# Moving the low-part split of the second-to-last expert slot from GpSimd to VectorE at the kernel's tail

A Trainium2 kernel in raw Bass, reviewed for correctness before it was run.

## The reference

~~~python
import numpy as np
import jax
import jax.numpy as jnp
def _softmax(x, axis=-1):
    return jax.nn.softmax(x, axis=axis)
def _gelu(x):
    return jax.nn.gelu(x, approximate=True)
def _silu(x):
    return jax.nn.silu(x)
def _sigmoid(x):
    return jax.nn.sigmoid(x)
def _layernorm(x, axis=-1, eps=1e-05):
    m = jnp.mean(x, axis=axis, keepdims=True)
    v = jnp.var(x, axis=axis, keepdims=True)
    return (x - m) / jnp.sqrt(v + eps)
def _scatter_add(tgt, idx, src, axis=0):
    return tgt.at[idx].add(src)
def _segment_sum(src, seg, n):
    return jax.ops.segment_sum(src, seg, n)
kernel_name = 'mk_metaformer_d1_conv_nchw256_r2_0886f8'
def setup_inputs(seed: int=0):
    np.random.seed(seed)
    _w = jnp.asarray
    def _rec_inputs():
        import jax
        import jax.numpy as jnp
        _gk = jax.random.key(seed)
        x = -0.0003929 + 0.9999 * jax.random.normal(jax.random.fold_in(_gk, 1), (16, 128, 32, 32), jnp.float32)
        return x
    x = _rec_inputs()
    def _L0_conv_setup():
        import jax, jax.numpy as jnp
        import numpy as np
        NUM_HEADS = 8
        HEAD_DIM = 32
        LATENT = NUM_HEADS * HEAD_DIM
        IN_CH = 128
        key = jax.random.key(seed)
        k1, k2, k3, k4 = jax.random.split(key, 4)
        b, c, h, w = (16, IN_CH, 32, 32)
        net = jax.random.normal(k1, (b, c, h, w), dtype=jnp.float32)
        w_qkv = jax.random.normal(k2, (3 * LATENT, c), dtype=jnp.float32) / np.sqrt(c)
        w_out = jax.random.normal(k3, (c, LATENT), dtype=jnp.float32) / np.sqrt(LATENT)
        b_out = jax.random.normal(k4, (c,), dtype=jnp.float32) * 0.01
        return {'net': net, 'w_qkv': w_qkv, 'w_out': w_out, 'b_out': b_out}
    _L0_conv_all = _L0_conv_setup()
    _L0_conv_in = {k: v for k, v in _L0_conv_all.items() if k in ('w_qkv', 'w_out', 'b_out')}
    del _L0_conv_all
    def _L0_ffn_setup():
        import jax, jax.numpy as jnp
        import numpy as np
        BN_EPS = 0.001
        def _bn(h, g, b, m, v):
            return g * (h - m) * jax.lax.rsqrt(v + BN_EPS) + b
        key = jax.random.key(seed)
        ks = jax.random.split(key, 8)
        B, F, Df = (128, 32, 128)
        E, H, D = (8, 128, 128)
        s1 = 1.0 / np.sqrt(Df)
        s2 = 1.0 / np.sqrt(H)
        return {'x': jax.random.normal(ks[0], (B, F, Df), jnp.float32), 'Wr': jax.random.normal(ks[1], (Df, E), jnp.float32) * s1, 'br': jnp.zeros((E,), jnp.float32), 'W1': jax.random.normal(ks[2], (E, Df, H), jnp.float32) * s1, 'b1': jnp.zeros((E, H), jnp.float32), 'g1': jnp.ones((E, H), jnp.float32), 'be1': jnp.zeros((E, H), jnp.float32), 'm1': jnp.zeros((E, H), jnp.float32), 'v1': jnp.ones((E, H), jnp.float32), 'W2': jax.random.normal(ks[3], (E, H, H), jnp.float32) * s2, 'b2': jnp.zeros((E, H), jnp.float32), 'g2': jnp.ones((E, H), jnp.float32), 'be2': jnp.zeros((E, H), jnp.float32), 'm2': jnp.zeros((E, H), jnp.float32), 'v2': jnp.ones((E, H), jnp.float32), 'Wo': jax.random.normal(ks[4], (E, H, D), jnp.float32) * s2, 'bo': jnp.zeros((E, D), jnp.float32)}
    _L0_ffn_all = _L0_ffn_setup()
    _L0_ffn_in = {k: v for k, v in _L0_ffn_all.items() if k in ('Wr', 'br', 'W1', 'b1', 'g1', 'be1', 'm1', 'v1', 'W2', 'b2', 'g2', 'be2', 'm2', 'v2', 'Wo', 'bo')}
    del _L0_ffn_all
    return {'x': x, 'L0_conv_w_qkv': _L0_conv_in['w_qkv'], 'L0_conv_w_out': _L0_conv_in['w_out'], 'L0_conv_b_out': _L0_conv_in['b_out'], 'L0_ffn_Wr': _L0_ffn_in['Wr'], 'L0_ffn_br': _L0_ffn_in['br'], 'L0_ffn_W1': _L0_ffn_in['W1'], 'L0_ffn_b1': _L0_ffn_in['b1'], 'L0_ffn_g1': _L0_ffn_in['g1'], 'L0_ffn_be1': _L0_ffn_in['be1'], 'L0_ffn_m1': _L0_ffn_in['m1'], 'L0_ffn_v1': _L0_ffn_in['v1'], 'L0_ffn_W2': _L0_ffn_in['W2'], 'L0_ffn_b2': _L0_ffn_in['b2'], 'L0_ffn_g2': _L0_ffn_in['g2'], 'L0_ffn_be2': _L0_ffn_in['be2'], 'L0_ffn_m2': _L0_ffn_in['m2'], 'L0_ffn_v2': _L0_ffn_in['v2'], 'L0_ffn_Wo': _L0_ffn_in['Wo'], 'L0_ffn_bo': _L0_ffn_in['bo']}
def reference(x, L0_conv_w_qkv, L0_conv_w_out, L0_conv_b_out, L0_ffn_Wr, L0_ffn_br, L0_ffn_W1, L0_ffn_b1, L0_ffn_g1, L0_ffn_be1, L0_ffn_m1, L0_ffn_v1, L0_ffn_W2, L0_ffn_b2, L0_ffn_g2, L0_ffn_be2, L0_ffn_m2, L0_ffn_v2, L0_ffn_Wo, L0_ffn_bo):
    import jax
    import jax.numpy as jnp
    def _L0_conv_ref(net, w_qkv, w_out, b_out):
        import jax, jax.numpy as jnp
        import numpy as np
        NUM_HEADS = 8
        HEAD_DIM = 32
        LATENT = NUM_HEADS * HEAD_DIM
        IN_CH = 128
        b, c, h, w = net.shape
        n = h * w
        qkv = jnp.einsum('bchw,oc->bohw', net, w_qkv).reshape(b, 3, NUM_HEADS, HEAD_DIM, n)
        q, k, v = (qkv[:, 0], qkv[:, 1], qkv[:, 2])
        k = jax.nn.softmax(k, axis=-1)
        context = jnp.einsum('bhdn,bhen->bhde', k, v)
        out = jnp.einsum('bhde,bhdn->bhen', context, q)
        out = out.reshape(b, LATENT, h, w)
        out = jnp.einsum('blhw,cl->bchw', out, w_out) + b_out[None, :, None, None]
        return out
    def _L0_ffn_ref(x, Wr, br, W1, b1, g1, be1, m1, v1, W2, b2, g2, be2, m2, v2, Wo, bo):
        import jax, jax.numpy as jnp
        import numpy as np
        BN_EPS = 0.001
        def _bn(h, g, b, m, v):
            return g * (h - m) * jax.lax.rsqrt(v + BN_EPS) + b
        feat = jnp.mean(x, axis=0)
        w = jax.nn.softmax(feat @ Wr + br, axis=-1)
        h = jnp.einsum('bfd,edh->bfeh', x, W1) + b1
        h = jax.nn.relu(_bn(h, g1, be1, m1, v1))
        h = jnp.einsum('bfeh,ehk->bfek', h, W2) + b2
        h = jax.nn.relu(_bn(h, g2, be2, m2, v2))
        y = jnp.einsum('bfeh,ehd->bfed', h, Wo) + bo
        return jnp.einsum('bfed,fe->bfd', y, w)
    def _gn(v, G=32, eps=1e-05):
        B_, C_, H_, W_ = v.shape
        g = v.reshape(B_, G, C_ // G, H_, W_)
        m = jnp.mean(g, axis=(2, 3, 4), keepdims=True)
        s = jnp.var(g, axis=(2, 3, 4), keepdims=True)
        return ((g - m) / jnp.sqrt(s + eps)).reshape(v.shape)
    def _ln_c(v, eps=1e-06):
        m = jnp.mean(v, axis=1, keepdims=True)
        s = jnp.var(v, axis=1, keepdims=True)
        return (v - m) / jnp.sqrt(s + eps)
    def _ln_t(v, eps=1e-05):
        m = jnp.mean(v, axis=-1, keepdims=True)
        s = jnp.var(v, axis=-1, keepdims=True)
        return (v - m) / jnp.sqrt(s + eps)
    def _to_tokens(v):
        B_, C_, H_, W_ = v.shape
        return v.reshape(B_, C_, H_ * W_).transpose(0, 2, 1)
    def _from_tokens(t, like):
        B_, C_, H_, W_ = like.shape
        return t.transpose(0, 2, 1).reshape(B_, C_, H_, W_)
    x = x + _L0_conv_ref(_ln_c(x), L0_conv_w_qkv, L0_conv_w_out, L0_conv_b_out)
    t = _to_tokens(x)
    t = t + _L0_ffn_ref(_ln_t(t), L0_ffn_Wr, L0_ffn_br, L0_ffn_W1, L0_ffn_b1, L0_ffn_g1, L0_ffn_be1, L0_ffn_m1, L0_ffn_v1, L0_ffn_W2, L0_ffn_b2, L0_ffn_g2, L0_ffn_be2, L0_ffn_m2, L0_ffn_v2, L0_ffn_Wo, L0_ffn_bo)
    x = _from_tokens(t, x)
    return x
_drawn_inputs = setup_inputs
def setup_inputs(seed=0):
    import zlib
    import numpy as np
    out = dict(_drawn_inputs(seed))
    spreads = {'L0_ffn_br': (0.0, 0.305),
     'L0_ffn_b1': (0.0, 0.482),
     'L0_ffn_g1': (1.0, 0.2),
     'L0_ffn_be1': (0.0, 0.5),
     'L0_ffn_m1': (0.0, 0.474),
     'L0_ffn_v1': (1.0, 0.6),
     'L0_ffn_b2': (0.0, 0.349),
     'L0_ffn_g2': (1.0, 0.2),
     'L0_ffn_be2': (0.0, 0.369),
     'L0_ffn_m2': (0.0, 0.357),
     'L0_ffn_v2': (1.0, 0.6),
     'L0_ffn_bo': (0.0, 0.1)}
    factors = {'L0_conv_b_out': 6.122}
    for name, (base, spread) in spreads.items():
        noise = np.random.default_rng([zlib.crc32(name.encode()), seed]).standard_normal(out[name].shape)
        drawn = base * np.exp(spread * noise) if base else spread * noise
        out[name] = jnp.asarray(drawn.astype(out[name].dtype))
    for name, factor in factors.items():
        out[name] = (out[name] * factor).astype(out[name].dtype)
    return out
~~~

## The kernel before

This version passed the check below.

Parts that the change does not touch are left out, as marked.

~~~python
from contextlib import ExitStack
import numpy as np
import concourse.bass as bass
from concourse import mybir
F32 = mybir.dt.float32
F32R = mybir.dt.float32r
ALU = mybir.AluOpType
ACT = mybir.ActivationFunctionType
AX = mybir.AxisListType
IMAGES, C, SIDE = 16, 128, 32
PIXELS = SIDE * SIDE
CHUNKS = PIXELS // 128
HEADS, HEAD_DIM = 8, 32
LATENT = HEADS * HEAD_DIM
EXPERTS, HIDDEN = 8, 128
BANK = 512
LN_C_EPS, LN_T_EPS, BN_EPS = 1e-6, 1e-5, 1e-3
G1, V1, B1, M1, BE1, G2, V2, B2, M2, BE2 = range(10)
S1, T1, S2 = range(3)
MINUS_HALF, BN_EPS_K, ONE_C, MINUS_ONE = range(4)
CONSTANTS = {MINUS_HALF: -0.5, BN_EPS_K: BN_EPS, ONE_C: 1.0 / C, MINUS_ONE: -1.0}
TWO_MEAN, DIFFERENCE, SQUARES, BETWEEN, MINUS_MEAN, WITHIN, VARIANCE = range(7)
SHIFT, RSTD = range(2)
# ... lines 24 to 29 left out
def metaformer_kernel(nc, x, w_qkv, w_out, b_out, Wr, br, W1, W2, Wo, small, bo, ident_in, heads_in, out):
    SLOTS = IMAGES * EXPERTS
    L3_LAG = 4
    RING = 4
    BRIDGED = 6
    EARLY = 3
    ROUTER_AT = 24
    LAST_PIECES = [slice(0, BANK), slice(BANK, BANK + 256), slice(BANK + 256, PIXELS)]
    CONSTANTS_SET = 9 + len(CONSTANTS)
    x1_dram = nc.dram_tensor("x1_scratch", [IMAGES, C, PIXELS], F32, kind="Internal").ap()
    rows_dram = nc.dram_tensor("rows_scratch", [IMAGES + 4, 1, 3 * PIXELS], F32, kind="Internal").ap()
    route_dram = nc.dram_tensor("route_scratch", [EXPERTS, PIXELS], F32, kind="Internal").ap()
    with ExitStack() as ctx:
        def sb(name, shape, dt=F32):
            return ctx.enter_context(nc.sbuf_tensor(name, shape, dt))
        def sem(name):
            return ctx.enter_context(nc.semaphore(name))
        psum = ctx.enter_context(nc.psum_tensor("psum", [128, 8, BANK], F32))
# ... lines 48 to 151 left out
        SHARED = IMAGES - 4
# ... lines 153 to 179 left out
        h2_hi = [sb(f"h2_hi{p}", [HIDDEN, PIXELS], F32R) for p in range(2)] + xn_hi
        h2_lo = [sb(f"h2_lo{p}", [HIDDEN, PIXELS], F32R) for p in range(2)] + xn_lo
        x_in = [route_all[:, 6], route_all[:, 7], z2_early[0], z2_early[1]]
        x_tokens = [xT[:], as_tokens(4), xs_in[1][:].rearrange("p (n c) -> p n c", c=C), as_tokens(5)]
        x1_tokens = [x1T[:], w_raw[:, 2]]
        last_tokens, spare_norm = as_tokens(5), as_tokens(4)
        def rstd_rows(t):
            return xs_in[0][:] if isinstance(t, int) and t < 4 else w_raw[:, 0].rearrange("p e h -> p (e h)")
        by_head = feat_most[:].rearrange("p (j n) -> p j n", j=2)
        woutT = xs_in[0][:, 0:LATENT]
# ... lines 190 to 199 left out
        bias_done, bias_moved, feat_most_moved = sem("bias_done"), sem("bias_moved"), sem("feat_most_moved")
        l1_done, l2_done, l3_done = sem("l1_done"), sem("l2_done"), sem("l3_done")
        h1_hi_done, h1_lo_done, z2_moved = sem("h1_hi_done"), sem("h1_lo_done"), sem("z2_moved")
        t2_ready, wo_t2_done, bo_full_done = sem("t2_ready"), sem("wo_t2_done"), sem("bo_full_done")
        bo_copied, wr_scaled = sem("bo_copied"), sem("wr_scaled")
        shares_done, shares_moved, shares_turned = sem("shares_done"), sem("shares_moved"), sem("shares_turned")
        part_done = sem("part_done")
        h2w_done, h2_hi_done, h2_lo_done = sem("h2w_done"), sem("h2_hi_done"), sem("h2_lo_done")
        last_done, last_low_done = sem("last_done"), sem("last_low_done")
        xs_hi_done, xs_lo_done, x1_biased, out_done = sem("xs_hi_done"), sem("xs_lo_done"), sem("x1_biased"), sem("out_done")
        def slots(engine, slot, begin=BRIDGED):
            period = 2 * EXPERTS
            first = L3_LAG + EXPERTS
            for s in range(begin, first):
                slot(s, s, s // EXPERTS)
            trips = (SLOTS - first) // period - 1
            with engine.Fori(0, trips) as i:
                for k in range(first, first + period):
                    slot(period * i + k, k % period, 2 * i + k // EXPERTS)
            for s in range(first + trips * period, SLOTS + L3_LAG):
                slot(s, s % period, s // EXPERTS)
        def exists(s):
            return not isinstance(s, int) or 0 <= s < SLOTS
        block = ctx.enter_context(nc.Block())
        @block.sync
        def _(sp):
# ... lines 226 to 246 left out
            def step(t, r, s, n, a, c, f, d):
# ... lines 248 to 250 left out
                if a:
                    sp.wait_ge(rows_stored[p], stored_count(t, p))
                    wait(sp, x_scaled, t)
                    if at(t, 0):
                        sp.wait_ge(by_head_done, 1)
                    if not isinstance(t, int):
                        sp.wait_ge(w_split, 2)
                    sp.dma_start(rstd_rows(t), rows_dram[t, 0:1, PIXELS:2 * PIXELS].to_broadcast([128, PIXELS])).then_inc(r_loaded, 16)
                if not isinstance(t, int) or t >= 2:
                    sp.wait_ge(x1_stored[p], 8 * t - 8 * p)
                if not isinstance(t, int) or t + 4 < IMAGES:
                    sp.wait_ge(xn_lo_done, t + 1)
                    wait(sp, y_moved, t)
# ... lines 264 to 270 left out
                if at(t, IMAGES - 1):
# ... lines 272 to 274 left out
                    sp.dma_start(xs_in[1][:], x1_dram[1]).then_inc(xs_loaded[1], 16)
                if not isinstance(t, int) or t >= 2:
                    sp.wait_ge(x1t_done, t - 1)
                sp.dma_start(x_res[p][:], x[t]).then_inc(res_loaded[p], 16)
# ... lines 279 to 327 left out
        def _(pe):
            def step(t, r, s, n, a, c, f, d):
# ... lines 330 to 344 left out
                if f:
                    pe.wait_ge(x1_done, t - 1)
                    turn(p_chan, lambda n: x_res[p][:, 128 * n:128 * (n + 1)]).then_inc(x1t_done, 1)
                if s and not at(t, 0):
                    turn_x(t + 3, (r + 3) % 4, 2 * t + 1)
                if at(t, IMAGES - 1):
# ... lines 351 to 410 left out
            def turn_rows(t, k, bank):
                pe.wait_ge(ln_done, t + 3)
                wait(pe, rows_moved, t + 1)
                if bank is p_e and not at(t, -1):
                    pe.wait_ge(e_moved, 4 * t + 4)
                pe.transpose(bank[0:3 * CHUNKS, 384:512],
# ... lines 417 to 446 left out
            def k_half(t, p, j):
                half = slice(128 * j, 128 * (j + 1))
                if j == 0:
# ... lines 450 to 453 left out
                    else:
                        pe.wait_ge(xn_lo_done, t + 1)
                        pe.wait_ge(copy1_done, min(t + 3, IMAGES) if isinstance(t, int) else t + 3)
                if at(t, 0) and j == 1:
                    pe.wait_ge(by_head_moved, 1)
                for n in range(2):
                    px = slice(BANK * n, BANK * (n + 1))
                    if at(t, 0) and (j, n) == (0, 1):
                        pe.wait_ge(xn_lo_done, 1)
                    for w, xs in ((wkT_hi, xn_hi), (wkT_lo, xn_hi), (wkT_hi, xn_lo)):
                        mm = pe.matmul(k_out[j][:, px], w[:, half], xs[p][:, px],
                                       start=w is wkT_hi and xs is xn_hi, stop=xs is xn_lo)
                    mm.then_inc(k_done, 1)
            def turn_e(t, i):
# ... lines 468 to 478 left out
            def add_g(t, r, i):
                pe.wait_ge(e_moved, 4 * t + i + 1)
                if at(t, 0) and i == 0:
                    pe.wait_ge(bo_full_done, 1)
                for n in range(2):
# ... lines 484 to 488 left out
            def layer(dst, which, e, hi, lo, first, last):
                for w, part in ((w_hi, hi), (w_lo, hi), (w_hi, lo)):
                    for n in range(2):
                        px = slice(BANK * n, BANK * (n + 1))
                        mm = pe.matmul(dst[:, px], w[:, which, e, :], part[:, px],
                                       start=first and w is w_hi and part is hi, stop=last and part is lo, skip_group_check=True)
                return mm
            def router_product(first, source, column, start, stop):
                for j in range(4):
                    mm = pe.matmul(p_chan[32 * j:32 * (j + 1), first:first + 256], wr_wide[:, ROUTER_AT - column:ROUTER_AT - column + 32],
                                   source[:, 256 * j:256 * (j + 1)], start=start, stop=stop, skip_group_check=True)
                return mm
            def turn_shares(k, first):
                for n in range(2):
                    mm = pe.transpose(p_chan[:, first + 128 * n:first + 128 * (n + 1)], router_shares[:, k, 128 * n:128 * (n + 1)], ident[:])
                mm.then_inc(shares_turned, 1)
            def half_layer1(dst, s, n):
                px = slice(BANK * n, BANK * (n + 1))
                for w, part in ((w_hi, xs_hi[0]), (w_lo, xs_hi[0]), (w_hi, xs_lo[0])):
                    mm = pe.matmul(dst[:, px], w[:, 0, s, :], part[:, px], start=w is w_hi and part is xs_hi[0],
                                   stop=part is xs_lo[0], skip_group_check=True)
                return mm
            def half_layer2(n):
                px = slice(BANK * n, BANK * (n + 1))
                for w, part in ((w_hi, h1_hi[0]), (w_lo, h1_hi[0]), (w_hi, h1_lo[0])):
                    mm = pe.matmul(z2[:, px], w[:, 1, 0, :], part[:, px], start=w is w_hi and part is h1_hi[0],
                                   stop=part is h1_lo[0], skip_group_check=True)
                return mm
            def layer1_into(dst, s):
                layer(dst, 0, s, xs_hi[0], xs_lo[0], True, True).then_inc(l1_done, 1)
            def layer1(s, k, image):
                e, p = k % EXPERTS, k // EXPERTS
                if e == 0:
                    pe.wait_ge(xs_lo_done, image + 1)
                wait(pe, h1_lo_done, s - 1)
                layer(z1[k % 2], 0, e, xs_hi[p], xs_lo[p], True, True).then_inc(l1_done, 1)
            def layer2(s, k):
                pe.wait_ge(h1_lo_done, s + 1)
                if isinstance(s, int) and s <= EARLY:
                    wait(pe, z2_moved, s)
                elif at(s, EARLY + 1):
                    pe.wait_ge(h2w_done, EARLY)
                elif not at(s, SLOTS - 1):
                    pe.wait_ge(h2w_done, s)
                layer(z1[(k + 1) % 2] if at(s, SLOTS - 1) else z2, 1, k % EXPERTS, h1_hi[k % 2], h1_lo[k % 2],
                      True, True).then_inc(l2_done, 1)
            def layer3(s, k, image):
                e, r = (k - L3_LAG) % EXPERTS, (k - L3_LAG) % RING
                if not at(s, SLOTS - 1 + L3_LAG):
                    pe.wait_ge(h2_lo_done, s - L3_LAG + 1)
                if isinstance(s, int) and s == L3_LAG:
                    pe.wait_ge(bias_moved, 1)
                elif e == 0:
                    pe.wait_ge(out_done, image)
                if isinstance(s, int) and s == SLOTS - 1 + L3_LAG:
                    for n in range(2):
                        px = slice(BANK * n, BANK * (n + 1))
                        pe.wait_ge(last_low_done, n + 1)
                        for w, part in ((w_hi, h2_hi), (w_lo, h2_hi), (w_hi, h2_lo)):
                            mm = pe.matmul(y[:, px], w[:, 2, e, :], part[r][:, px], start=False, stop=part is h2_lo,
                                           skip_group_check=True)
                        mm.then_inc(l3_done, 1)
                else:
                    layer(y, 2, e, h2_hi[r], h2_lo[r], e == 0, e == EXPERTS - 1).then_inc(l3_done, 1)
            pe.wait_ge(const_set, 1)
            keep_running(6)
            pe.wait_ge(ident_loaded, 16)
            pe.wait_ge(x0_loaded, 16)
            turn_part(p_k, 128, lambda n: x_in[0][:, 128 * n:128 * (n + 1)], 0, 4).then_inc(x0_turned, 1)
            pe.wait_ge(in_loaded[0], 16)
            turn_part(p_k, 128, lambda n: x_in[0][:, 128 * n:128 * (n + 1)], 4, CHUNKS).then_inc(tx_done, 1)
            keep_running(5)
            pe.wait_ge(attn_w, 3 * 16)
            for j in range(2):
                mm = pe.transpose(p_chan[:, BANK + 128 * j:BANK + 128 * (j + 1)],
                                  wout_sb[:, 128 * j:128 * (j + 1)], ident[:])
            mm.then_inc(wT_done, 1)
            keep_running(5)
            pe.wait_ge(wk_centred, 1)
            for k in range(2):
                mm = pe.transpose(p_chan[:, 128 * k:128 * (k + 1)], wqkv_sb[:, 2 + k, :], ident[:])
            mm.then_inc(wkT_done, 1)
            pe.wait_ge(ln_done, 1)
            for first in (0, 4):
                turn_part(p_tok, 128, lambda n: norms[:, 2, RSTD, 0, n:n + 1].to_broadcast([128, 128]),
                          first, first + 4).then_inc(r0_spread, 1)
            pe.wait_ge(in_loaded[1], 16)
            turn(p_late, lambda n: x_in[1][:, 128 * n:128 * (n + 1)]).then_inc(tx_done, 1)
            pe.wait_ge(wk_moved, 1)
            pe.wait_ge(wout_turned, 1)
            pe.wait_ge(w_centred, 1)
            pe.wait_ge(x0_scaled, 2)
            products_by_head()
            rounds(pe, step)
            pe.wait_ge(g_moved, IMAGES)
            heads_out()
            pe.wait_ge(h1_lo_done, 1)
            half_layer1(p_k, 1, 0)
            pe.wait_ge(y_moved, IMAGES)
            for j in range(2):
# ... lines 589 to 645 left out
            def slot(s, k, image):
                if exists(s):
                    layer1(s, k, image)
                if exists(s - 1):
                    layer2(s - 1, k - 1)
                if exists(s - L3_LAG):
                    layer3(s, k, image)
            slots(pe, slot, BRIDGED + 1)
        @block.scalar
        def _(act):
# ... lines 656 to 658 left out
            def step(t, r, s, n, a, c, f, d):
# ... lines 660 to 683 left out
                move_e(t, r, 1)
                if s and not at(t, 0):
                    copy_x(t + 3, (r + 3) % 4)
                if at(t, IMAGES - 1):
# ... lines 688 to 691 left out
                if at(t, IMAGES - 2):
                    first_xs_high(0)
                if a and not at(t, 0):
                    high_part(t, (r + 1) % 4, q)
                if not late:
                    move_e(t, r, 2)
                if at(t, IMAGES - 1):
# ... lines 699 to 713 left out
                if at(t, 2):
                    act.wait_ge(scaled, 2)
                    expert_weights_high(1)
                if d and not at(t, IMAGES - 1):
                    norm2_high(t - 3, r, x1_tokens[q], xn2T)
            def copy_x(u, k, src=p_k):
# ... lines 720 to 737 left out
            def move_rows(index, q, bank):
                act.wait_ge(rows_turned, index + 1)
                if not isinstance(index, int) or index >= 2:
                    act.wait_ge(rows_stored[q], stored_count(index, q) - 16)
                nc.scalar.activation(rows_out[q][:], bank[0:3 * CHUNKS, 384:512], ACT.Identity,
# ... lines 743 to 775 left out
            def h2_high(s, k):
                r = k % RING
                if at(s, SLOTS - 1):
                    for n in range(2):
                        px = slice(BANK * n, BANK * (n + 1))
                        act.wait_ge(h2w_done, SLOTS + n)
                        act.wait_ge(l3_done, SLOTS - RING)
                        nc.scalar.copy(h2_hi[r][:, px], h2w[r][:, px]).then_inc(h2_hi_done, 1)
                    return
                act.wait_ge(h2w_done, s + 2 if at(s, EARLY - 1) else s + 1)
                wait(act, l3_done, s - RING + 1)
                nc.scalar.copy(h2_hi[r][:], h2w[r]).then_inc(h2_hi_done, 1)
            act.dma_start(ident[:], ident_in).then_inc(ident_loaded, 16)
            act.dma_start(small_sb[:], small).then_inc(small_loaded, 16)
# ... lines 790 to 842 left out
            def slot(s, k, image):
                if exists(s) and not at(s, BRIDGED):
                    h1_high(s, k)
                if exists(s - 2):
                    h2_high(s - 2, k - 2)
                if k % EXPERTS == 4 and exists(s + EXPERTS):
                    p = 1 - k // EXPERTS
                    act.wait_ge(xs_made, image + 2)
# ... lines 851 to 854 left out
        def _(dve):
            flat = [w_raw[:, k].rearrange("p e h -> p (e h)") for k in range(3)]
            def step(t, r, s, n, a, c, f, d):
# ... lines 858 to 881 left out
                if at(t, 1):
                    scale_weights(1)
                if n and not at(t, 1):
                    statistics(t, slice(0 if n else 1, 2 if d else 1))
                if at(t, 0):
# ... lines 887 to 889 left out
                if c:
                    dve.wait_ge(m_hi_done, t)
                    nc.vector.tensor_tensor(mT_lo[:], p_g[:, 256:384], mT_hi[:].bitcast(F32), ALU.subtract).then_inc(m_lo_done, 1)
                if at(t, 1):
                    statistics(t, OF_X)
# ... lines 895 to 903 left out
                if a:
                    dve.wait_ge(xn_hi_done, t + 2)
                    nc.vector.tensor_tensor(xn_lo[q][:], x_in[(r + 1) % 4], xn_hi[q][:].bitcast(F32), ALU.subtract).then_inc(xn_lo_done, 1)
                if s:
                    halves(0, x_tokens[(r + 3) % 4], t + 3)
# ... lines 909 to 925 left out
            def centre(k, n, order):
# ... lines 927 to 930 left out
                return nc.vector.tensor_tensor(wqkv_sb[:, k:k + n, :], wqkv_sb[:, k:k + n, :],
                                               w_mean[:, k:k + n].unsqueeze(2).to_broadcast([128, n, C]), ALU.subtract)
            def scale_weights(k):
                dve.wait_ge(expert_w, 6 * 16)
# ... lines 935 to 943 left out
            def statistics(t, ks):
# ... lines 945 to 950 left out
                nc.vector.tensor_tensor(o[:, TWO_MEAN], h[:, :, :, 1], h[:, :, :, 4], ALU.add)
                nc.vector.tensor_tensor(o[:, DIFFERENCE], h[:, :, :, 1], h[:, :, :, 4], ALU.subtract)
                nc.vector.tensor_tensor(o[:, SQUARES], h[:, :, :, 2], h[:, :, :, 5], ALU.add).then_inc(sums_done, 1)
                dve.wait_ge(sums_done, t + 3)
# ... lines 955 to 969 left out
            def h1_low(s, k, src=None):
                r = k % 2
                dve.wait_ge(h1_hi_done, s + 1)
                nc.vector.scalar_tensor_tensor(out=h1_lo[r][:], in0=z1[r] if src is None else src, scalar=0.0, in1=h1_hi[r][:].bitcast(F32),
                                               op0=ALU.max, op1=ALU.subtract).then_inc(h1_lo_done, 1)
            def weigh(s, k):
                e = k % EXPERTS
                z, weights = z2, route_all[:, e, :]
                if isinstance(s, int) and s < EARLY:
                    dve.wait_ge(z2_moved, s + 1)
                    z = z2_early[s]
                else:
                    dve.wait_ge(l2_done, s + 1)
                    if at(s, SLOTS - 1):
                        z = z1[(k + 1) % 2]
                if at(s, 0) or at(s, 1):
                    dve.wait_ge(spread, s + 1)
                    weights = (p_late, p_k)[s]
                elif isinstance(s, int) and s < EXPERTS + 2:
                    dve.wait_ge(route_loaded[e], 16)
                wait(dve, h2_hi_done, s - RING + 1)
                wait(dve, h2_lo_done, s - RING + 1)
                pieces = (slice(0, BANK), slice(BANK, PIXELS)) if at(s, SLOTS - 1) else (slice(0, PIXELS),)
                for px in pieces:
                    nc.vector.scalar_tensor_tensor(out=h2w[k % RING][:, px], in0=z[:, px], scalar=minus_t2[:, e:e + 1], in1=weights[:, px],
                                                   op0=ALU.max, op1=ALU.mult).then_inc(h2w_done, 1)
            def finish(b, p):
                dve.wait_ge(l3_done, EXPERTS * (b + 1))
                dve.wait_ge(x1_biased, b + 1)
                nc.vector.tensor_tensor(x_res[p][:], y, x_res[p][:], ALU.add).then_inc(out_done, 1)
# ... lines 1000 to 1011 left out
            dve.wait_ge(wk_hi_done, 1)
            nc.vector.tensor_tensor(wkT_lo[:], p_chan[:, 0:LATENT], wkT_hi[:].bitcast(F32), ALU.subtract).then_inc(wk_moved, 1)
            scale_first(0)
            scale_first(1)
            dve.wait_ge(xn0_hi_done, 1)
            nc.vector.tensor_tensor(xn_lo[0][:, 0:BANK], x_in[0][:, 0:BANK], xn_hi[0][:, 0:BANK].bitcast(F32),
                                    ALU.subtract).then_inc(xn0_lo_done, 1)
            dve.wait_ge(xn_hi_done, 1)
            nc.vector.tensor_tensor(xn_lo[0][:, BANK:PIXELS], x_in[0][:, BANK:PIXELS], xn_hi[0][:, BANK:PIXELS].bitcast(F32),
                                    ALU.subtract).then_inc(xn_lo_done, 1)
            halves(0, x_tokens[1], 1)
            statistics(-1, OF_X)
# ... lines 1024 to 1034 left out
            dve.wait_ge(m_hi_done, IMAGES)
            nc.vector.tensor_tensor(mT_lo[:], p_g[:, 256:384], mT_hi[:].bitcast(F32), ALU.subtract).then_inc(m_lo_done, 1)
            dve.wait_ge(mx_done, IMAGES)
            dve.wait_ge(res_loaded[1], 8 * IMAGES)
# ... lines 1039 to 1049 left out
                return norms[:, k, RSTD, 1, :].rearrange("p (j c) -> p j c", j=4).unsqueeze(3).to_broadcast([128, 4, 2, EXPERTS])
            dve.wait_ge(shares_turned, 1)
            dve.wait_ge(ln_done, IMAGES + 4)
            nc.vector.tensor_tensor(by_chunk(terms_sum[:, 0]), by_pixel(p_chan[:, BANK:BANK + 256])[:, :, :, 0:EXPERTS], factor(1), ALU.mult)
            dve.wait_ge(shares_turned, 2)
            nc.vector.tensor_tensor(by_chunk(terms_sum[:, 1]), by_pixel(p_chan[:, 0:256])[:, :, :, 0:EXPERTS],
                                    by_chunk(br_sb[:].unsqueeze(1).to_broadcast([128, CHUNKS, EXPERTS])), ALU.add).then_inc(part_done, 1)
            dve.wait_ge(part_done, 2)
            nc.vector.tensor_tensor(terms_sum[:, 0], terms_sum[:, 0], terms_sum[:, 1], ALU.add)
            dve.wait_ge(ln_done, IMAGES + 5)
            nc.vector.tensor_tensor(by_chunk(terms_sum[:, 2]), by_pixel(p_chan[:, BANK:BANK + 256])[:, :, :, EXPERTS:2 * EXPERTS],
                                    factor(2), ALU.mult).then_inc(part_done, 1)
            dve.wait_ge(part_done, 3)
            nc.vector.tensor_tensor(logits[:], terms_sum[:, 0], terms_sum[:, 2], ALU.add).then_inc(step_done, 1)
            dve.wait_ge(step_done, 1)
            nc.vector.tensor_reduce(top[:], logits[:], AX.X, ALU.max).then_inc(step_done, 1)
            dve.wait_ge(step_done, 2)
            nc.vector.tensor_tensor(shifted[:], logits[:], top[:].unsqueeze(2).to_broadcast([128, CHUNKS, EXPERTS]),
                                    ALU.subtract).then_inc(step_done, 1)
            dve.wait_ge(grown_done, 1)
            nc.vector.tensor_reduce(total[:], grown[:], AX.X, ALU.add).then_inc(step_done, 1)
            dve.wait_ge(step_done, 4)
            nc.vector.reciprocal(share[:], total[:]).then_inc(step_done, 1)
            dve.wait_ge(step_done, 5)
            nc.vector.tensor_tensor(route[:].rearrange("p e n -> p n e"), grown[:], share[:].unsqueeze(2).to_broadcast([128, CHUNKS, EXPERTS]),
                                    ALU.mult).then_inc(route_done, 1)
            h1_low(3, 3)
            h1_low(4, 4)
            weigh(0, 0)
            weigh(1, 1)
            weigh(3, 3)
            weigh(2, 2)
            h1_low(5, 5)
            weigh(4, 4)
            def slot(s, k, image):
                if k % EXPERTS == L3_LAG and exists(s - EXPERTS):
                    finish(image - 1, 1 - k // EXPERTS)
                if exists(s):
                    h1_low(s, k)
                if exists(s - 1):
                    weigh(s - 1, k - 1)
            slots(dve, slot)
            r = (SLOTS - 1) % RING
            for n in range(2):
                px = slice(BANK * n, BANK * (n + 1))
                dve.wait_ge(h2_hi_done, SLOTS + n)
                nc.vector.tensor_tensor(h2_lo[r][:, px], h2w[r][:, px], h2_hi[r][:, px].bitcast(F32),
                                        ALU.subtract).then_inc(last_low_done, 1)
            dve.wait_ge(x1_biased, IMAGES)
            for n, px in enumerate(LAST_PIECES):
                dve.wait_ge(l3_done, SLOTS + (n > 0))
                nc.vector.tensor_tensor(x_res[1][:, px], y[:, px], x_res[1][:, px], ALU.add).then_inc(last_done, 1)
        @block.gpsimd
        def _(pool):
            nc.gpsimd.memset(minus_mean[:], -1.0 / 128).then_inc(const_set, 1)
            nc.gpsimd.memset(feat[:], 0.0).then_inc(const_set, 1)
            nc.gpsimd.memset(row_bias[:], 0.0).then_inc(const_set, 1)
            nc.gpsimd.memset(t2_diag[:], 0.0).then_inc(const_set, 1)
            nc.gpsimd.memset(wr_wide[:], 0.0).then_inc(const_set, 1)
            for k, value in CONSTANTS.items():
                nc.gpsimd.memset(const[:, k], value).then_inc(const_set, 1)
            nc.gpsimd.memset(norms[:], 0.0).then_inc(const_set, 1)
            nc.gpsimd.memset(eps[:, 0], LN_C_EPS).then_inc(const_set, 1)
            nc.gpsimd.memset(eps[:, 1], LN_T_EPS).then_inc(const_set, 1)
            pool.wait_ge(const_set, CONSTANTS_SET - 1)
            nc.gpsimd.memset(row_bias[0:CHUNKS], 1.0).then_inc(const_set, 1)
            steps = [0]
            def bn(ins):
                steps[0] += 1
                ins.then_inc(bn_step, 1)
                pool.wait_ge(bn_step, steps[0])
            pool.wait_ge(small_loaded, 16)
            def scales(k, g, v, s):
                bn(nc.gpsimd.tensor_tensor(bn_std[:, k], small_sb[:, v], const[:, BN_EPS_K, 0:EXPERTS], ALU.add))
                bn(nc.gpsimd.tensor_tensor(bn_tmp[:, k], bn_std[:, k], const[:, MINUS_HALF, 0:EXPERTS], ALU.pow))
                bn(nc.gpsimd.tensor_tensor(cols[:, s], bn_tmp[:, k], small_sb[:, g], ALU.mult))
            def first_layer():
                scales(0, G1, V1, S1)
                nc.gpsimd.tensor_copy(ln_wait[:], cols[:, S1]).then_inc(scale1_done, 1)
            def first_shifts():
                bn(nc.gpsimd.tensor_tensor(bn_std[:, 0], small_sb[:, B1], small_sb[:, M1], ALU.subtract))
                bn(nc.gpsimd.tensor_tensor(bn_tmp[:, 0], bn_std[:, 0], cols[:, S1], ALU.mult))
                bn(nc.gpsimd.tensor_tensor(bn_std[:, 0], bn_tmp[:, 0], small_sb[:, BE1], ALU.add))
                nc.gpsimd.tensor_tensor(cols[:, T1], bn_std[:, 0], const[:, ONE_C, 0:EXPERTS], ALU.mult).then_inc(first_cols_done, 1)
            def second_layer():
                scales(1, G2, V2, S2)
                bn(nc.gpsimd.tensor_tensor(bn_std[:, 1], small_sb[:, B2], small_sb[:, M2], ALU.subtract))
                bn(nc.gpsimd.tensor_tensor(bn_tmp[:, 1], bn_std[:, 1], cols[:, S2], ALU.mult))
                nc.gpsimd.tensor_tensor(t2[:], bn_tmp[:, 1], small_sb[:, BE2], ALU.add).then_inc(cols_done, 1)
# ... lines 1139 to 1174 left out
            def low_part(k, count):
                pool.wait_ge(w_hi_done, count)
                nc.gpsimd.tensor_tensor(w_lo[:, k].rearrange("p e h -> p (e h)"), w_raw[:, k].rearrange("p e h -> p (e h)"),
                                        w_hi[:, k].rearrange("p e h -> p (e h)").bitcast(F32), ALU.subtract).then_inc(w_split, 1)
            def split_low(b, p):
                pool.wait_ge(xs_hi_done, b + 1)
                nc.gpsimd.tensor_tensor(xs_lo[p][:], xs_in[p][:], xs_hi[p][:].bitcast(F32), ALU.subtract).then_inc(xs_lo_done, 1)
            def h2_low(s, k):
                r = k % RING
                pool.wait_ge(h2_hi_done, s + 1)
                nc.gpsimd.tensor_tensor(h2_lo[r][:], h2w[r], h2_hi[r][:].bitcast(F32), ALU.subtract).then_inc(h2_lo_done, 1)
            def step(t, r, s, n, a, c, f, d):
                q = 1 - r % 2
# ... lines 1188 to 1191 left out
                if at(t, 3):
                    low_part(1, 3)
                if a:
                    pool.wait_ge(var_done, t + 3)
                    scale_x(t, (r + 1) % 4)
                if n or d:
                    statistics(t, r, slice(0 if n else 1, 2 if d else 1))
                if at(t, IMAGES - 2):
                    pool.wait_ge(xn_lo_done, IMAGES)
                    split_low(0, 0)
                if d:
                    norm2(t - 3, r, x1_tokens[q], xn2T, range(scalar_share(t - 3), CHUNKS))
                    if at(t, IMAGES - 1):
                        statistics(IMAGES, 0, OF_X1)
                    add_feature(t - 3, xn2T)
            def add_feature(image, normed):
                pool.wait_ge(norm2_first, image + 1)
                pool.wait_ge(norm2_last, image + 1)
                wait(pool, feat_done, image)
                nc.gpsimd.tensor_tensor(feat[:], feat[:], normed[:], ALU.add).then_inc(feat_done, 1)
            statistics(-2, 2, OF_X)
            first_shifts()
            second_layer()
            statistics(-1, 3, OF_X)
            rounds(pool, step)
            def bias_x1(b, p):
                pool.wait_ge(x1_loaded[p], 8 * b + (8 if p else 16))
                nc.gpsimd.tensor_tensor(x_res[p][:], x_res[p][:], bias_out, ALU.add).then_inc(x1_biased, 1)
            norm2(IMAGES - 3, 0, x1_tokens[1], spare_norm, range(4, CHUNKS))
            statistics(IMAGES + 1, 1, OF_X1)
            add_feature(IMAGES - 3, spare_norm)
            scale_xs(1, 1)
            statistics(IMAGES + 2, 2, OF_X1)
            pool.wait_ge(route_done, 1)
            shift_xs(1, 1)
            split_low(1, 1)
            h2_low(0, 0)
            h2_low(1, 1)
            h2_low(2, 2)
            pool.wait_ge(bias_moved, 1)
            h2_low(3, 3)
            def slot(s, k, image):
                if exists(s - 2) and not at(s, SLOTS + 1):
                    h2_low(s - 2, k - 2)
                if k % EXPERTS == 1 and exists(s + EXPERTS):
                    scale_xs(image + 1, 1 - k // EXPERTS)
                if k % EXPERTS == 3 and exists(s + EXPERTS):
                    shift_xs(image + 1, 1 - k // EXPERTS)
                if k % EXPERTS == 5 and exists(s + EXPERTS):
                    split_low(image + 1, 1 - k // EXPERTS)
                if k % EXPERTS == 7 and exists(s + EXPERTS):
                    bias_x1(image, k // EXPERTS)
                if at(s, SLOTS - 5):
                    bias_x1(IMAGES - 1, 1)
            slots(pool, slot)
def kernel(x, L0_conv_w_qkv, L0_conv_w_out, L0_conv_b_out, L0_ffn_Wr, L0_ffn_br, L0_ffn_W1, L0_ffn_b1, L0_ffn_g1,
           L0_ffn_be1, L0_ffn_m1, L0_ffn_v1, L0_ffn_W2, L0_ffn_b2, L0_ffn_g2, L0_ffn_be2, L0_ffn_m2, L0_ffn_v2,
           L0_ffn_Wo, L0_ffn_bo):
    import concourse.bacc as bacc
    from concourse.bass_utils import run_bass_kernel_spmd as run
    small = np.stack([np.asarray(a) for a in (
        L0_ffn_g1, L0_ffn_v1, L0_ffn_b1, L0_ffn_m1, L0_ffn_be1,
        L0_ffn_g2, L0_ffn_v2, L0_ffn_b2, L0_ffn_m2, L0_ffn_be2)]).transpose(2, 0, 1)
    arrays = {
        "x": np.asarray(x).reshape(IMAGES, C, PIXELS),
        "w_qkv": np.asarray(L0_conv_w_qkv),
        "w_out": np.asarray(L0_conv_w_out),
        "b_out": np.asarray(L0_conv_b_out).reshape(C, 1),
        "Wr": np.asarray(L0_ffn_Wr),
        "br": np.ascontiguousarray(np.broadcast_to(np.asarray(L0_ffn_br)[None, :], (128, EXPERTS))),
        "W1": np.asarray(L0_ffn_W1),
        "W2": np.asarray(L0_ffn_W2),
        "Wo": np.asarray(L0_ffn_Wo),
        "small": np.ascontiguousarray(small),
        "bo": np.asarray(L0_ffn_bo),
        "ident": np.eye(128, dtype=np.float32),
        "heads": np.kron(np.eye(128 // HEAD_DIM), np.ones((HEAD_DIM, HEAD_DIM))).astype(np.float32),
    }
    nc = bacc.Bacc("TRN2", target_bir_lowering=False, num_devices=1)
    arrays = {f"in_{name}": np.ascontiguousarray(a) for name, a in arrays.items()}
    args = [nc.dram_tensor(name, a.shape, F32, kind="ExternalInput").ap() for name, a in arrays.items()]
    out = nc.dram_tensor("out_0", [IMAGES, C, PIXELS], F32, kind="ExternalOutput").ap()
    metaformer_kernel(nc, *args, out)
    result = run(nc, [arrays], core_ids=[0]).results[0]["out_0"]
    return result.reshape(IMAGES, C, SIDE, SIDE)
~~~

## The change

In the expert pipeline, GpSimd computes the low part `h2_lo` of each weighted hidden tile, except for the last slot, which VectorE already does in two halves. At the tail VectorE has nothing left to do while the slower GpSimd subtraction for slot 126 sits on the path to the last matmuls. The change gives slot 126 to VectorE as well, signalled on `last_low_done`. The last slot's two halves move up to counts 2 and 3 of that semaphore.

~~~diff
--- before.py
+++ after.py
@@ -533,18 +533,20 @@
                 layer(z1[(k + 1) % 2] if at(s, SLOTS - 1) else z2, 1, k % EXPERTS, h1_hi[k % 2], h1_lo[k % 2],
                       True, True).then_inc(l2_done, 1)
             def layer3(s, k, image):
                 e, r = (k - L3_LAG) % EXPERTS, (k - L3_LAG) % RING
-                if not at(s, SLOTS - 1 + L3_LAG):
+                if at(s, SLOTS - 2 + L3_LAG):
+                    pe.wait_ge(last_low_done, 1)
+                elif not at(s, SLOTS - 1 + L3_LAG):
                     pe.wait_ge(h2_lo_done, s - L3_LAG + 1)
                 if isinstance(s, int) and s == L3_LAG:
                     pe.wait_ge(bias_moved, 1)
                 elif e == 0:
                     pe.wait_ge(out_done, image)
                 if isinstance(s, int) and s == SLOTS - 1 + L3_LAG:
                     for n in range(2):
                         px = slice(BANK * n, BANK * (n + 1))
-                        pe.wait_ge(last_low_done, n + 1)
+                        pe.wait_ge(last_low_done, n + 2)
                         for w, part in ((w_hi, h2_hi), (w_lo, h2_hi), (w_hi, h2_lo)):
                             mm = pe.matmul(y[:, px], w[:, 2, e, :], part[r][:, px], start=False, stop=part is h2_lo,
                                            skip_group_check=True)
                         mm.then_inc(l3_done, 1)
@@ -1088,8 +1090,12 @@
                     h1_low(s, k)
                 if exists(s - 1):
                     weigh(s - 1, k - 1)
             slots(dve, slot)
+            r = (SLOTS - 2) % RING
+            dve.wait_ge(h2_hi_done, SLOTS - 1)
+            dve.wait_ge(l3_done, SLOTS - 1 - RING)
+            nc.vector.tensor_tensor(h2_lo[r][:], h2w[r], h2_hi[r][:].bitcast(F32), ALU.subtract).then_inc(last_low_done, 1)
             r = (SLOTS - 1) % RING
             for n in range(2):
                 px = slice(BANK * n, BANK * (n + 1))
                 dve.wait_ge(h2_hi_done, SLOTS + n)
@@ -1230,9 +1236,9 @@
             h2_low(2, 2)
             pool.wait_ge(bias_moved, 1)
             h2_low(3, 3)
             def slot(s, k, image):
-                if exists(s - 2) and not at(s, SLOTS + 1):
+                if exists(s - 2) and not at(s, SLOTS) and not at(s, SLOTS + 1):
                     h2_low(s - 2, k - 2)
                 if k % EXPERTS == 1 and exists(s + EXPERTS):
                     scale_xs(image + 1, 1 - k // EXPERTS)
                 if k % EXPERTS == 3 and exists(s + EXPERTS):
~~~

## The check

The check is the build for the chip, then a run in the instruction-level simulator with its race detector on. The run must end, and the outputs must be finite and agree with the reference within bounds. The ways it can end:

A. it passes
B. a data race: two accesses to the same memory (SBUF, PSUM or DRAM) that nothing orders, a PSUM bank conflict among them
C. a semaphore race: a wait that different increments can meet, or an increment or clear that is not ordered with a wait and can change what the wait sees
D. deadlock or hang: instructions wait on each other for ever, whether the build finds the cycle, the simulator stops, or the run times out
E. NaN or inf turns up in an output or on the way
F. wrong values: finite, but they differ from the reference by more than the check allows
G. a read of memory that was never written or still holds another tile's data, or an access out of bounds
H. the build refuses the kernel: no space, an operand or instruction that the hardware rules do not allow, or a check of the builder such as low-precision accumulation
I. the chip stops the program with an error

## The review, before the run

`SLOTS` = 128, `RING` = 4, `L3_LAG` = 4. In `slots`, `first` = 12, `period` = 16 and `trips` = 6, so the loop covers slots 12 to 107. Slots 108 to 131 are unrolled with integer `s`. Every new `at(...)` test names slot 128 or 130, so each falls in unrolled code. In the loop the other `at(s, SLOTS - ...)` tests already rely on a symbolic `s` not matching.

**Counts on `h2_lo_done`.** GpSimd now skips `s` = 128 and 129, so it makes `h2_low` for slots 0 to 125 and the semaphore ends at 126.
- `layer3` for slot 125 waits for 126, which is met.
- Slot 126 (`s` = 130) takes the new branch and no longer waits for 127. Slot 127 (`s` = 131) takes neither branch.
- The last `weigh`, slot 127, waits for 127 - 4 + 1 = 124.
- No shown wait needs 127.

**Counts on `last_low_done`.** Only VectorE increments it, in program order: 1 for slot 126, then 2 and 3 for the halves of slot 127. PE waits for 1, then `n + 2` = 2 and 3. No count can be met by the wrong half.

**Ring index.** VectorE uses `(SLOTS - 2) % RING` = 2. PE at `s` = 130 has `k` = 2, so `e` = (2 - 4) % 8 = 6 and `r` = (2 - 4) % 4 = 2. Both agree with slot 126.

**Reads by the new subtraction.** It reads `h2w[2]` and `h2_hi[2]`.
- `dve.wait_ge(h2_hi_done, SLOTS - 1)` waits for 127, which is `h2_high(126)`, since ScalarE adds one per slot through 126.
- That copy itself waited for `h2w_done` 127, so VectorE's own write of `h2w[2]` is ordered by semaphore too. The Trainium skill's page on VectorE's perf modes says program order alone does not make a same-engine read-after-write safe, so this chain matters.
- No later `weigh` or `h2_high` reuses ring entry 2, because slot 130 does not exist.

**Write of `h2_lo[2]`.**
- The previous reader is PE's `layer3` for slot 122. `dve.wait_ge(l3_done, SLOTS - 1 - RING)` waits for 123, which is exactly slots 0 to 122 complete.
- The previous writer is GpSimd's `h2_low(122)`. PE waited for `h2_lo_done` 123 before that matmul, and `weigh(126)` waited for 123 on VectorE directly.
- The alias `h2_lo[2]` = `xn_lo[0]` belongs to the attention phase and was used this way for many earlier slots.

**PE reads for slot 126.** `h2_hi[2]` was formerly ordered through GpSimd. It is now ordered through `last_low_done` 1, which follows VectorE's wait on `h2_hi_done`. For slot 127, counts 2 and 3 follow `h2_hi_done` 128 and 129, as before.

**Deadlock.** This deserves the least trust, since VectorE now feeds PE one slot earlier.
- VectorE reaches the new code after `weigh(127)`, which needs `l2_done` 128. PE issues that layer 2 at `s` = 128, ahead of the new wait at `s` = 130.
- `h2_high(126)` needs `h2w_done` 127 and `l3_done` 123. The latter comes from PE at `s` = 126.
- PE's `layer3` for slots 123 to 125 needs only GpSimd's `h2_low`, issued at GpSimd slots 125 to 127.
- `layer3` for slot 120 needs `out_done` 15, from `finish(14)` at VectorE slot 124, before the tail.
- No cycle remains.

**PSUM and output.** Bank use is unchanged. `l3_done` still reaches 127 after slot 126, then 128 and 129, so the `LAST_PIECES` waits hold. The accumulation order into `y` is also unchanged, and slot 127 still has `start=False`.

**Operands and numerics.** The instruction has the form of the existing half-tile subtraction: fp32 `h2w`, bitcast `h2_hi`, F32R output. All operands are full-partition SBUF tiles, and `h2w[r]` was already passed whole to ScalarE and GpSimd. The arithmetic is the same fp32 subtraction. Every column of `h2_lo[2]` is written before PE reads it.

**Remaining risk.** An unshown wait on `h2_lo_done` 127 or on the old `last_low_done` numbering would break. Every shown user of those two semaphores has been accounted for, and the output stores follow `out_done` or `last_done`.

Chances: A 95%, B 1.5%, C 0.5%, D 1.5%, E 0.2%, F 0.7%, G 0.2%, H 0.3%, I 0.1%.

Forecast: A

## The result

The version passed the check. It also gave the right result on a Trainium2 chip.

## An earlier try

An earlier version of this change failed with a semaphore race:

~~~text
SemaphoreRace: DVE (I-5169) increments semaphore 224:h2_lo_done from 126 to 127 and is not ordered after PE (I-2871)'s wait for it >= 125, which can be met by Pool (I-5762) (incremented it to 125) and also by this update: on hardware the wait may pass after either.
~~~

From that version to this one:

~~~diff
--- before.py
+++ after.py
@@ -528,28 +528,30 @@
                     wait(pe, z2_moved, s)
                 elif at(s, EARLY + 1):
                     pe.wait_ge(h2w_done, EARLY)
                 elif not at(s, SLOTS - 1):
                     pe.wait_ge(h2w_done, s)
                 layer(z1[(k + 1) % 2] if at(s, SLOTS - 1) else z2, 1, k % EXPERTS, h1_hi[k % 2], h1_lo[k % 2],
                       True, True).then_inc(l2_done, 1)
             def layer3(s, k, image):
                 e, r = (k - L3_LAG) % EXPERTS, (k - L3_LAG) % RING
-                if not at(s, SLOTS - 1 + L3_LAG):
+                if at(s, SLOTS - 2 + L3_LAG):
+                    pe.wait_ge(last_low_done, 1)
+                elif not at(s, SLOTS - 1 + L3_LAG):
                     pe.wait_ge(h2_lo_done, s - L3_LAG + 1)
                 if isinstance(s, int) and s == L3_LAG:
                     pe.wait_ge(bias_moved, 1)
                 elif e == 0:
                     pe.wait_ge(out_done, image)
                 if isinstance(s, int) and s == SLOTS - 1 + L3_LAG:
                     for n in range(2):
                         px = slice(BANK * n, BANK * (n + 1))
-                        pe.wait_ge(last_low_done, n + 1)
+                        pe.wait_ge(last_low_done, n + 2)
                         for w, part in ((w_hi, h2_hi), (w_lo, h2_hi), (w_hi, h2_lo)):
                             mm = pe.matmul(y[:, px], w[:, 2, e, :], part[r][:, px], start=False, stop=part is h2_lo,
                                            skip_group_check=True)
                         mm.then_inc(l3_done, 1)
                 else:
                     layer(y, 2, e, h2_hi[r], h2_lo[r], e == 0, e == EXPERTS - 1).then_inc(l3_done, 1)
             pe.wait_ge(const_set, 1)
             keep_running(6)
             pe.wait_ge(ident_loaded, 16)
@@ -1085,19 +1087,20 @@
                 if k % EXPERTS == L3_LAG and exists(s - EXPERTS):
                     finish(image - 1, 1 - k // EXPERTS)
                 if exists(s):
                     h1_low(s, k)
                 if exists(s - 1):
                     weigh(s - 1, k - 1)
             slots(dve, slot)
             r = (SLOTS - 2) % RING
             dve.wait_ge(h2_hi_done, SLOTS - 1)
-            nc.vector.tensor_tensor(h2_lo[r][:], h2w[r], h2_hi[r][:].bitcast(F32), ALU.subtract).then_inc(h2_lo_done, 1)
+            dve.wait_ge(l3_done, SLOTS - 1 - RING)
+            nc.vector.tensor_tensor(h2_lo[r][:], h2w[r], h2_hi[r][:].bitcast(F32), ALU.subtract).then_inc(last_low_done, 1)
             r = (SLOTS - 1) % RING
             for n in range(2):
                 px = slice(BANK * n, BANK * (n + 1))
                 dve.wait_ge(h2_hi_done, SLOTS + n)
                 nc.vector.tensor_tensor(h2_lo[r][:, px], h2w[r][:, px], h2_hi[r][:, px].bitcast(F32),
                                         ALU.subtract).then_inc(last_low_done, 1)
             dve.wait_ge(x1_biased, IMAGES)
             for n, px in enumerate(LAST_PIECES):
                 dve.wait_ge(l3_done, SLOTS + (n > 0))
~~~

## Which parts matter

Each of these was run through the same check:

- the change without its part at lines 537 to 537 (from `if not at(s, SLOTS - 1 + L3_LAG):`) of the kernel before: deadlocked ("DeadlockException: Deadlock detected! / simulate(): machine quiescent with 32 timeline(s) still parked — deadlock: /   core 0 I-2885: parked on DeviceAcquire { device: Engine { engine: PE, component: WAIT_STAGE }, role: OTHER, parts: DeviceParts { mask: 65535, mode: 0 } }")
- the change without its part at lines 546 to 546 (from `pe.wait_ge(last_low_done, n + 1)`) of the kernel before: failed with a data race ("RaceCondition: Single-core race (core 0) / READ(xn_hi1) without proper synchronization with prior op WRITE(xn_hi1) which is Activation instruction #584, but this READ is only synchronized with Activation instructions through #583. / Prior Instruction I-3889 : ACT TensorCopy wait:S[l3_done]>=124 out=[dt.float32r@xn_hi1_set:[[1024, 128], [1, 512]]] in=[dt.float32@feat_most_set:[[1024, 128], [1, 512]]]  update:S[h2_hi_done]++1")
- the change without its part at lines 1092 to 1092 (from `r = (SLOTS - 1) % RING`) of the kernel before: deadlocked ("DeadlockException: Deadlock detected! / simulate(): machine quiescent with 13 timeline(s) still parked — deadlock: /   core 0 I-2896: parked on DeviceAcquire { device: Engine { engine: PE, component: WAIT_STAGE }, role: OTHER, parts: DeviceParts { mask: 65535, mode: 0 } }")

## Why

**One writer per counter.** This is the riskiest place, and the earlier try decides it. That version put VectorE's slot-126 subtraction on `h2_lo_done`, which GpSimd also increments. The tool named a PE wait for `>= 125`. By `pe.wait_ge(h2_lo_done, s - L3_LAG + 1)` that is `s` = 128, the wait for slot 124.

VectorE's increment was held only by `dve.wait_ge(h2_hi_done, SLOTS - 1)` and by its earlier code. Its last `weigh` waits for `h2_lo_done` 124. It could therefore supply the step to 125 before GpSimd had written the low part of slot 124. In the reported run VectorE's step went from 126 to 127, so the order happened to be harmless there. The fault is that hardware need not keep it.

In the final version GpSimd alone increments `h2_lo_done` in the lines printed, up to 126 after slot 125. In those lines VectorE alone increments `last_low_done`, in program order: 1 for slot 126, then 2 and 3 for the halves of slot 127.

**PE's wait for slot 126.** The new branch at `s` = 130 is `pe.wait_ge(last_low_done, 1)`. Without it, the old line asks for `h2_lo_done` 127. In GpSimd's code the last increment is `h2_low` of slot 125, issued at `s` = 127, and slots 128 and 129 are skipped. PE then waits for an increment that no engine has left to make. The run with this part left out deadlocked.

**PE's waits for slot 127.** These became `pe.wait_ge(last_low_done, n + 2)`. With `n + 1`, the first half would start on count 1, which marks slot 126 only and follows `h2_hi_done` 127. ScalarE signals the halves of slot 127 as 128 and 129. The run with this part left out raced on `xn_hi1`, which is `h2_hi[3]`, the ring entry of slot 127. The message does not print which half was read.

**VectorE's new instruction.** With the inserted block left out, VectorE produces only counts 1 and 2, both for slot 127.
- In PE's code order, slot 126 waits for 1, the first half of slot 127 waits for 2, and the second half waits for 3.
- By the code the first two waits are met by the wrong events, and the third is never met.
- That run deadlocked, as the count predicts.

**Reuse of `h2_lo[2]`.** The previous reader is PE's layer 3 for slot 122. `dve.wait_ge(l3_done, SLOTS - 1 - RING)` waits for 123, which covers it. ScalarE's `h2_high(126)` also waits for `l3_done` 123 before it raises `h2_hi_done` to 127. By reading, the direct wait therefore repeats an order that already exists through ScalarE.

**GpSimd's skip.** If `not at(s, SLOTS)` were missing, GpSimd would also write `h2_lo[2]` for slot 126, with nothing shown to order it against VectorE. That is a likely data race; not run.

**Not settled.** The new `l3_done` wait was never removed alone. No timing is shown, so no gain in speed is established. The semaphore uses in the lines left out cannot be read, though the passing run covers them.

## On a chip

The version also gave the right result on a Trainium2 chip, so correctness there is seen for the run reported. One right result does not by itself show that an order is enforced: the earlier try's message says that on hardware the wait may pass after either update, so the ordering claim rests on the race detector and the code. Whether the move saves time on the chip rests on nothing shown.

## The review in hindsight

The review forecast a pass, and it was right. The deciding step was to count the two semaphores apart and by writer. For `last_low_done` it wrote "Only VectorE increments it, in program order", with 1, 2 and 3 matched to the three PE waits. For `h2_lo_done` it found an end value of 126 and no shown wait that needs 127. Those counts are what the earlier try and all three runs with a part left out turn on.

It also checked the ring entry, the reader at slot 122 and the path from `weigh(127)` to PE with real numbers, and each figure agrees with the code.

One small gap remains. It credited the order against PE's slot-122 read to the new `l3_done` wait. Its deadlock paragraph also noted that `h2_high(126)` needs `l3_done` 123. It did not join the two and say that the new wait repeats an order already carried by `h2_hi_done` 127. This does not affect the forecast.

## What to carry to other kernels

When work moves from one engine to another and the new engine would increment the old engine's semaphore, check that its increment is ordered after every wait that is meant to be met without it, or after all the increments that such a wait is meant to count. A total that comes out right in one run is not enough. If the work joins a semaphore that already has counts, shift every wait for a later count on it, and replace the old wait that the former engine no longer feeds by a wait for the new count. The runs with parts left out show the cost: a missed shift gave a data race, and a stale wait or a missing increment gave a deadlock.
